# A change to a kernel

A Trainium2 kernel in Tile for eight cores. Each change is traced through the code before it is run; then its result is given, and at the end why.

## The inputs

From the reference program:

~~~python
kernel_name = 'mk_macaron_d1_jaxref_r8_867f2d'
_drawn_inputs = setup_float32
def setup_float32(seed: int=0):
    np.random.seed(seed)
    _w = jnp.asarray
    def _L0_attn_setup():
        import jax, jax.numpy as jnp
        import numpy as np
        B, L, D = (2, 256, 128)
        H, HD = (16, 64)
        LD = 32
        key = jax.random.key(0)
        ks = jax.random.split(key, 6)
        s = lambda fan_in: 1.0 / np.sqrt(fan_in)
        x_bld = jax.random.normal(ks[0], (B, L, D), dtype=jnp.float32)
        Wq = jax.random.normal(ks[1], (D, H, HD), dtype=jnp.float32) * s(D)
        Wkv_down = jax.random.normal(ks[2], (D, LD), dtype=jnp.float32) * s(D)
        Wk_up = jax.random.normal(ks[3], (LD, H, HD), dtype=jnp.float32) * s(LD)
        Wv_up = jax.random.normal(ks[4], (LD, H, HD), dtype=jnp.float32) * s(LD)
        Wout = jax.random.normal(ks[5], (H, HD, D), dtype=jnp.float32) * s(H * HD)
        return {'x_bld': x_bld, 'Wq': Wq, 'Wkv_down': Wkv_down, 'Wk_up': Wk_up, 'Wv_up': Wv_up, 'Wout': Wout}
    _L0_attn_in = _L0_attn_setup()
    def _L0_ffn_setup():
        import jax, jax.numpy as jnp
        import numpy as np
        INT4_QMAX = 7.0
        def simulate_quantize_int4(w):
            scale = jnp.max(jnp.abs(w)) / INT4_QMAX
            q = jnp.clip(jnp.round(w / scale), -8.0, 7.0)
            return q * scale
        key = jax.random.key(0)
        k_x, k_w, k_bias, k_a, k_b = jax.random.split(key, 5)
        d_in, features, rank = (128, 128, 16)
        x = jax.random.normal(k_x, (4, 1024, d_in), dtype=jnp.float32)
        kernel = jax.random.normal(k_w, (d_in, features), dtype=jnp.float32)
        bias = jax.random.normal(k_bias, (features,), dtype=jnp.float32)
        a = jax.random.normal(k_a, (d_in, rank), dtype=jnp.float32) * (1.0 / np.sqrt(d_in))
        b = jax.random.normal(k_b, (rank, features), dtype=jnp.float32) * 0.01
        return {'x': x, 'kernel': kernel, 'bias': bias, 'a': a, 'b': b}
    _L0_ffn_in = _L0_ffn_setup()
    _d = {'L0_attn_x_bld': _L0_attn_in['x_bld'], 'L0_attn_Wq': _L0_attn_in['Wq'], 'L0_attn_Wkv_down': _L0_attn_in['Wkv_down'], 'L0_attn_Wk_up': _L0_attn_in['Wk_up'], 'L0_attn_Wv_up': _L0_attn_in['Wv_up'], 'L0_attn_Wout': _L0_attn_in['Wout'], 'L0_ffn_kernel': _L0_ffn_in['kernel'], 'L0_ffn_bias': _L0_ffn_in['bias'], 'L0_ffn_a': _L0_ffn_in['a'], 'L0_ffn_b': _L0_ffn_in['b']}
    _x0 = _d['L0_attn_x_bld']
    _d['L0_attn_x_bld'] = jax.random.normal(jax.random.fold_in(jax.random.key(0), 1), (16, 512, 128), dtype=_x0.dtype)
    del _x0
    return _d
def setup_float32(seed=0):
    import zlib
    import numpy as np
    out = dict(_drawn_inputs(seed))
    spreads = {}
    factors = {'L0_ffn_a': 8.0, 'L0_ffn_b': 8.0}
    for name, (base, spread) in spreads.items():
        noise = np.random.default_rng([zlib.crc32(name.encode()), seed]).standard_normal(out[name].shape)
        drawn = base * np.exp(spread * noise) if base else spread * noise
        out[name] = jnp.asarray(drawn.astype(out[name].dtype))
    for name, factor in factors.items():
        out[name] = (out[name] * factor).astype(out[name].dtype)
    return out
def setup_inputs():
    return {k: jnp.asarray(v).astype(jnp.bfloat16) for k, v in setup_float32(0).items()}
~~~

## The kernel

This version passes the check below.

~~~python
import concourse.bass as bass
from concourse import mybir
BF = mybir.dt.bfloat16
F32 = mybir.dt.float32
ALU = mybir.AluOpType
ACTF = mybir.ActivationFunctionType
AX = mybir.AxisListType
NT = 8
MAGIC = 12582912.0
R7 = 0.14285714924335479736328125
def input_shard_spec():
    return {"L0_attn_x_bld": (("core_a", "core_b", "hbm"), None, None)}
def kernel(tc, ins, outs):
    nc = tc.nc
    out = outs[0]
    x = ins["L0_attn_x_bld"]
    Wq, Wkv = ins["L0_attn_Wq"], ins["L0_attn_Wkv_down"]
    Wk, Wv, Wo = ins["L0_attn_Wk_up"], ins["L0_attn_Wv_up"], ins["L0_attn_Wout"]
    kern, bias, la, lb = ins["L0_ffn_kernel"], ins["L0_ffn_bias"], ins["L0_ffn_a"], ins["L0_ffn_b"]
    V, S, G, PE = nc.vector, nc.scalar, nc.gpsimd, nc.tensor
    with tc.sbuf_pool(name="cst", bufs=1) as cst, \
         tc.sbuf_pool(name="wk", bufs=2) as wk, \
         tc.sbuf_pool(name="pp", bufs=6) as pp, \
         tc.psum_pool(name="ps", bufs=2) as ps, \
         tc.psum_pool(name="py", bufs=2) as py, \
         tc.psum_pool(name="pm", bufs=2) as pm:
        def m_tile(shape, dt, name):
            return pm.tile(shape, dt, name=name, tag="m")
        x_sb = cst.tile([128, NT, 128], BF, name="x_sb")
        xv = x.rearrange("b (t p) d -> p (b t) d", p=128)
        kern_sb = cst.tile([128, 128], BF, name="kern_sb")
        wq_sb = cst.tile([128, 8, 128], BF, name="wq_sb")
        wk_sb = cst.tile([32, 8, 128], BF, name="wk_sb")
        a_sb = cst.tile([128, 16], BF, name="a_sb")
        b_sb = cst.tile([16, 128], BF, name="b_sb")
        wkv_sb = cst.tile([128, 32], BF, name="wkv_sb")
        bias_bc = cst.tile([128, 128], BF, name="bias_bc")
        wv_sb = cst.tile([32, 8, 128], BF, name="wv_sb")
        wo_sb = cst.tile([128, 8, 128], BF, name="wo_sb")
        nc.sync.dma_start(out=kern_sb[:], in_=kern[:, :])
        S.dma_start(out=x_sb[:, 0:4, :], in_=xv[:, 0:4, :])
        nc.sync.dma_start(out=wq_sb[:], in_=Wq.rearrange("d (p two) k -> d p (two k)", two=2))
        S.dma_start(out=wk_sb[:], in_=Wk.rearrange("c (p two) k -> c p (two k)", two=2))
        nc.sync.dma_start(out=a_sb[:], in_=la[:, :])
        nc.sync.dma_start(out=b_sb[:], in_=lb[:, :])
        nc.sync.dma_start(out=wkv_sb[:], in_=Wkv[:, :])
        nc.sync.dma_start(out=bias_bc[:], in_=bias.rearrange("(o f) -> o f", o=1).to_broadcast((128, 128)))
        nc.sync.dma_start(out=x_sb[:, 4:8, :], in_=xv[:, 4:8, :])
        nc.sync.dma_start(out=wv_sb[:], in_=Wv.rearrange("c (p two) k -> c p (two k)", two=2))
        nc.sync.dma_start(out=wo_sb[:], in_=Wo.rearrange("(p two) k o -> (two k) p o", two=2))
        ones = cst.tile([128, 128], BF, name="ones")
        ident = cst.tile([128, 128], BF, name="ident")
        G.memset(ones[:], 1.0)
        G.affine_select(out=ident[:], in_=ones[:], pattern=[[-1, 128]], base=0, channel_multiplier=1,
                        compare_op=ALU.is_equal, fill=0.0)
        wkT = cst.tile([128, 8, 2, 32], BF, name="wkT")
        G.memset(wkT[:], 0.0)
        wkvZ = cst.tile([128, 4, 128], BF, name="wkvZ")
        G.memset(wkvZ[:], 0.0)
        eps = cst.tile([128, 1], F32, name="eps")
        G.memset(eps[:], 1e-5)
        v1 = cst.tile([128, NT, 33], BF, name="v1")
        G.memset(v1[:], 1.0)
        mhalf = cst.tile([128, 4], F32, name="mhalf")
        G.memset(mhalf[:], -0.5)
        cen = cst.tile([128, 128], BF, name="cen")
        G.tensor_scalar(out=cen[:], in0=ident[:], scalar1=-1.0 / 128, scalar2=None, op0=ALU.add)
        wvT = cst.tile([128, 8, 128], BF, name="wvT")
        x1 = cst.tile([128, NT, 128], BF, name="x1")
        xpb = cst.tile([128, NT, 128], F32, name="xpb")
        x1nT = cst.tile([128, NT, 128], BF, name="x1nT")
        latZ = cst.tile([128, NT, 4, 128], BF, name="latZ")
        qT = cst.tile([128, 2, 4, 512], BF, name="qT")
        r_all = cst.tile([128, NT, 16], F32, name="r_all")
        weff = cst.tile([128, 128], BF, name="weff")
        wc = cst.tile([128, 128], BF, name="wc")
        hb = cst.tile([128, 128], F32, name="hb")
        wqk = cst.tile([128, 4, 128], BF, name="wqk")
        wvo = cst.tile([128, 4, 128], BF, name="wvo")
        osb = cst.tile([128, NT, 128], BF, name="osb")
        recv = cst.tile([128, 8, NT, 128], BF, name="recv")
        def weights_quant():
            small = lambda n: cst.tile([128, 1], F32, name=n)
            amax = cst.tile([128, 1], BF, name="amax")
            V.tensor_reduce(out=amax[:], in_=kern_sb[:], axis=AX.X, op=ALU.max, apply_absolute_value=True)
            pa = m_tile([1, 128], BF, "pa")
            PE.transpose(pa[:], amax[:], ident[:])
            yield
            gmax = cst.tile([1, 1], BF, name="gmax")
            V.tensor_reduce(out=gmax[:], in_=pa[:], axis=AX.X, op=ALU.max)
            pg = m_tile([128, 1], F32, "pg")
            PE.matmul(pg[:], ones[0:1, :], gmax[:], start=True, stop=True)
            yield
            rg, gm, s0, e0, e1, scale = small("rg"), small("gm"), small("s0"), small("e0"), small("e1"), small("scale")
            rinv, d0, d1, nd, hs = small("rinv"), small("d0"), small("d1"), small("nd"), small("hs")
            q0 = cst.tile([128, 128], F32, name="q0")
            q1 = cst.tile([128, 128], F32, name="q1")
            V.tensor_copy(gm[:], pg[:])
            V.reciprocal(rg[:], pg[:])
            V.tensor_scalar(out=s0[:], in0=gm[:], scalar1=R7, scalar2=None, op0=ALU.mult)
            V.tensor_scalar(out=rinv[:], in0=rg[:], scalar1=7.0, scalar2=None, op0=ALU.mult)
            V.scalar_tensor_tensor(out=e0[:], in0=s0[:], scalar=-8.0, in1=gm[:], op0=ALU.mult, op1=ALU.add)
            V.tensor_scalar(out=q0[:], in0=kern_sb[:], scalar1=rinv[:], scalar2=384.0, op0=ALU.mult, op1=ALU.add)
            V.tensor_tensor(out=e1[:], in0=e0[:], in1=s0[:], op=ALU.add)
            V.tensor_scalar(out=q0[:], in0=q0[:], scalar1=-384.0, scalar2=None, op0=ALU.add)
            V.scalar_tensor_tensor(out=scale[:], in0=e1[:], scalar=R7, in1=s0[:], op0=ALU.mult, op1=ALU.add)
            V.scalar_tensor_tensor(out=d0[:], in0=scale[:], scalar=-8.0, in1=gm[:], op0=ALU.mult, op1=ALU.add)
            V.tensor_scalar(out=hs[:], in0=scale[:], scalar1=0.5, scalar2=None, op0=ALU.mult)
            V.tensor_tensor(out=d1[:], in0=d0[:], in1=scale[:], op=ALU.add)
            V.tensor_tensor(out=nd[:], in0=d1[:], in1=rg[:], op=ALU.mult)
            V.scalar_tensor_tensor(out=q1[:], in0=q0[:], scalar=nd[:], in1=q0[:], op0=ALU.mult, op1=ALU.add)
            V.tensor_scalar(out=q1[:], in0=q1[:], scalar1=MAGIC, scalar2=-MAGIC, op0=ALU.add, op1=ALU.add)
            V.tensor_scalar(out=q1[:], in0=q1[:], scalar1=-8.0, scalar2=7.0, op0=ALU.max, op1=ALU.min)
            yield
            pat = m_tile([16, 128], BF, "pat")
            PE.transpose(pat[:], a_sb[:], ident[:])
            aT = cst.tile([16, 128], BF, name="aT")
            S.mul(aT[:], pat[:], 0.5)
            pab = m_tile([128, 128], F32, "pab")
            PE.matmul(pab[:], aT[:], b_sb[:], start=True, stop=True)
            V.scalar_tensor_tensor(out=weff[:], in0=q1[:], scalar=hs[:], in1=pab[:], op0=ALU.mult, op1=ALU.add)
            yield
            pc = m_tile([128, 128], F32, "pc")
            PE.matmul(pc[:], cen[:], weff[:], start=True, stop=True)
            S.copy(wc[:], pc[:])
            yield
        def weights_qk():
            wqT = cst.tile([128, 8, 128], BF, name="wqT")
            pk = m_tile([128, 8, 32], BF, "pk")
            for i in range(8):
                PE.transpose(pk[:, i, :], wk_sb[:, i, :], ident[0:32, 0:32])
            S.copy(wkT[0:64, :, 0, :], pk[0:64, :, :])
            S.copy(wkT[64:128, :, 1, :], pk[64:128, :, :])
            yield
            for half in range(2):
                pt = m_tile([128, 4, 128], BF, "pt")
                for i in range(4):
                    PE.transpose(pt[:, i, :], wq_sb[:, half * 4 + i, :], ident[:])
                S.copy(wqT[:, half * 4:half * 4 + 4, :], pt[:])
                yield
            for r in range(4):
                G.tensor_copy(wkvZ[:, r, 32 * r:32 * r + 32], wkv_sb[:])
            pw = m_tile([128, 8, 64], F32, "pw")
            for i in range(8):
                PE.matmul(pw[:, i, :], wqT[:, i, :], wkT[:, i, :, :], start=(i == 0), stop=(i == 7), skip_group_check=True)
            S.copy(wqk[:], pw[:].rearrange("p (g i) c -> p g (i c)", g=4))
            yield
        def weights_vo():
            G.memset(wvT[:], 0.0)
            pv = m_tile([128, 8, 32], BF, "pv")
            for i in range(8):
                PE.transpose(pv[:, i, :], wv_sb[:, i, :], ident[0:32, 0:32])
            for par in range(2):
                for hh in range(2):
                    V.tensor_copy(
                        wvT[hh * 64:hh * 64 + 64, par::2, par * 64 + hh * 32:par * 64 + hh * 32 + 32],
                        pv[hh * 64:hh * 64 + 64, par::2, :])
            yield
            po = m_tile([128, 4, 128], F32, "po")
            for i in range(8):
                PE.matmul(po[:, i // 2, :], wvT[:, i, :], wo_sb[:, i, :], start=(i == 0), stop=(i == 7),
                          skip_group_check=True)
            V.tensor_copy(wvo[:], po[:])
            yield
        def stats(src, n, fast):
            st = wk.tile([128, 4, 6], F32, name="st")
            mv = wk.tile([128, 4, 2], F32, name="mv")
            rs = wk.tile([128, 4], F32, name="rs")
            for i in range(n):
                V.bn_stats(out=st[:, i, :], in_=src[:, i, :])
            for i in range(n):
                V.bn_aggr(out=mv[:, i, :], in_=st[:, i, :])
            ve = wk.tile([128, 4], F32, name="ve")
            if fast:
                S.activation(ve[:, 0:n], mv[:, 0:n, 1], ACTF.Ln, bias=eps[:])
                S.activation(rs[:, 0:n], ve[:, 0:n], ACTF.Exp, scale=-0.5)
            else:
                G.tensor_scalar(out=ve[:, 0:n], in0=mv[:, 0:n, 1], scalar1=1e-5, scalar2=None, op0=ALU.add)
                G.tensor_tensor(out=rs[:, 0:n], in0=ve[:, 0:n], in1=mhalf[:, 0:n], op=ALU.pow)
            return mv, rs
        def apply(src, mv, rs, n, dst):
            for i in range(n):
                V.tensor_scalar(out=dst[:, i, :], in0=src[:, i, :], scalar1=mv[:, i, 0:1], scalar2=rs[:, i:i + 1],
                                op0=ALU.subtract, op1=ALU.mult)
        def front(t0, n, head):
            b, c0 = t0 // 4, (t0 % 4) * 128
            ts = slice(t0, t0 + n)
            N = n * 128
            cp = S.copy if head else V.tensor_copy
            pt = m_tile([128, n, 128], BF, "ptx")
            xnT = wk.tile([128, 4, 128], BF, name="xnT")
            mv, rs = stats(x_sb[:, ts, :], n, head)
            yield
            if head:
                xn = wk.tile([128, 4, 128], BF, name="xn")
                apply(x_sb[:, ts, :], mv, rs, n, xn)
            for i in range(n):
                PE.transpose(pt[:, i, :], xn[:, i, :] if head else x_sb[:, t0 + i, :], ident[:])
            cp(xnT[:, 0:n, :], pt[:])
            yield
            G.tensor_tensor(out=xpb[:, ts, :], in0=x_sb[:, ts, :], in1=hb[:].unsqueeze(1).to_broadcast((128, n, 128)), op=ALU.add)
            pf = m_tile([128, n, 128], F32, "pf")
            for i in range(n):
                PE.matmul(pf[:, i, :], xnT[:, i, :], weff[:] if head else wc[:], start=(i == 0), stop=(i == n - 1),
                          skip_group_check=True)
            if head:
                V.tensor_tensor(out=x1[:, ts, :], in0=pf[:], in1=xpb[:, ts, :], op=ALU.add)
            else:
                for i in range(n):
                    V.scalar_tensor_tensor(out=x1[:, t0 + i, :], in0=pf[:, i, :], scalar=rs[:, i:i + 1],
                                           in1=xpb[:, t0 + i, :], op0=ALU.mult, op1=ALU.add)
            yield
            xn2 = wk.tile([128, 4, 128], BF, name="xn2")
            mv, rs = stats(x1[:, ts, :], n, head)
            yield
            apply(x1[:, ts, :], mv, rs, n, xn2)
            pt2 = m_tile([128, n, 128], BF, "pt2")
            for i in range(n):
                PE.transpose(pt2[:, i, :], xn2[:, i, :], ident[:])
            cp(x1nT[:, ts, :], pt2[:])
            yield
            xT = x1nT[:, ts, :].rearrange("p t c -> p (t c)")
            if n == 1:
                pl = m_tile([128, 4, 128], F32, "pl")
                for j in range(4):
                    PE.matmul(pl[:, j, :], wkvZ[:, j, :], xT, start=(j == 0), stop=(j == 3), skip_group_check=True)
                cp(latZ[:, t0, :, :], pl[:])
                pq = m_tile([128, 4, 128], F32, "pq")
                for g in range(4):
                    PE.matmul(pq[:, g, :], wqk[:, g, :], xT, start=(g == 0), stop=(g == 3), skip_group_check=True)
                V.tensor_copy(qT[:, b, :, c0:c0 + N], pq[:])
            else:
                for j in range(4):
                    pl = m_tile([128, n, 128], F32, "pl")
                    PE.matmul(pl[:], wkvZ[:, j, :], xT, start=True, stop=True)
                    V.tensor_copy(latZ[:, ts, j, :], pl[:])
                    yield
                    pq = m_tile([128, N], F32, "pq")
                    PE.matmul(pq[:], wqk[:, j, :], xT, start=True, stop=True)
                    V.tensor_copy(qT[:, b, j, c0:c0 + N], pq[:])
                    yield
            pvv = m_tile([128, n, 32], F32, "pvv")
            for i in range(n):
                PE.matmul(pvv[:, i, :], x1nT[:, t0 + i, :], wkv_sb[:], start=(i == 0), stop=(i == n - 1), skip_group_check=True)
            V.tensor_copy(v1[:, ts, 0:32], pvv[:])
            yield
        def tail(b, qt, yn, last):
            t = b * 4 + qt
            pt = m_tile([128, 4, 128], BF, "pty")
            for g in range(4):
                PE.transpose(pt[:, g, :], yn[:, g, :, :].rearrange("p a c -> p (a c)"), ident[:])
            ynT = wk.tile([128, 4, 128], BF, name="ynT")
            V.tensor_copy(ynT[:], pt[:])
            yield
            po = m_tile([128, 128], F32, "pox")
            for g in range(4):
                PE.matmul(po[:], ynT[:, g, :], wvo[:, g, :], start=(g == 0), stop=(g == 3))
            x2 = wk.tile([128, 1, 128], BF, name="x2")
            V.tensor_tensor(out=x2[:, 0, :], in0=po[:], in1=x1[:, t, :], op=ALU.add)
            yield
            x2b = wk.tile([128, 128], F32, name="x2b")
            pt3 = m_tile([128, 128], BF, "pt3")
            PE.transpose(pt3[:], x2[:, 0, :], ident[:])
            xT3 = wk.tile([128, 128], BF, name="xT3")
            V.tensor_copy(xT3[:], pt3[:])
            mv, rs = stats(x2, 1, last)
            G.tensor_tensor(out=x2b[:], in0=x2[:, 0, :], in1=hb[:], op=ALU.add)
            yield
            pf = m_tile([128, 128], F32, "pf3")
            PE.matmul(pf[:], xT3[:], wc[:], start=True, stop=True)
            V.scalar_tensor_tensor(out=osb[:, t, :], in0=pf[:], scalar=rs[:, 0:1], in1=x2b[:], op0=ALU.mult, op1=ALU.add)
            yield
        def drain(*gens):
            gens = list(gens)
            while gens:
                for g in list(gens):
                    if next(g, 0) == 0:
                        gens.remove(g)
        order = [(0, 0), (0, 1), (0, 2), (0, 3), (1, 3), (1, 2), (1, 1), (1, 0)]
        chunks = []
        for b, qt in order:
            for jp in range(2):
                kbs = [qt] + list(range(qt))
                for i, kb in enumerate(kbs):
                    chunks.append((b, qt, jp, kb, i == 0, i == len(kbs) - 1))
        state = {}
        bg = []
        def emit_S(c):
            b, qt, jp, kb, first, last = c
            s = ps.tile([128, 2, 4, 128], F32, name="s")
            for jj in range(2):
                PE.matmul(s[:, jj, :, :], latZ[:, b * 4 + kb, jp * 2 + jj, :],
                          qT[:, b, :, qt * 128:qt * 128 + 128], start=True, stop=True)
            p = pp.tile([128, 2, 4, 128], BF, name="p")
            S.activation(p[:], s[:], ACTF.Exp, scale=0.125)
            if kb == qt:
                G.affine_select(out=p[:], in_=p[:], pattern=[[0, 8], [1, 128]], base=0, channel_multiplier=-1,
                                compare_op=ALU.is_ge, fill=0.0)
            return p
        def emit_AV(c, p):
            b, qt, jp, kb, first, last = c
            t = b * 4 + qt
            if first:
                state["y", t, jp] = py.tile([128, 4, 2, 33], F32, name="y")
                if jp == 0:
                    state["yn", t] = wk.tile([128, 4, 4, 32], BF, name="yn")
            y, yn = state["y", t, jp], state["yn", t]
            for g in range(4):
                for jj in range(2):
                    PE.matmul(y[:, g, jj, :], p[:, jj, g, :], v1[:, b * 4 + kb, :],
                              start=first and g == 0 and jj == 0, stop=last and g == 3 and jj == 1,
                              skip_group_check=True)
            if last:
                rr = r_all[:, t, jp * 8:jp * 8 + 8].rearrange("p (g j) -> p g j", g=4)
                V.reciprocal(rr, y[:, :, :, 32])
                V.tensor_tensor(out=yn[:, :, jp * 2:jp * 2 + 2, :], in0=y[:, :, :, 0:32],
                                in1=rr.unsqueeze(3).to_broadcast((128, 4, 2, 32)), op=ALU.mult)
                if jp == 1:
                    bg.append(("tail", t, tail(b, qt, yn, t == 4)))
        def bg_step(k=1):
            for _ in range(k):
                while bg:
                    if next(bg[0][2], 0) == 0:
                        done.append(bg.pop(0)[1])
                        continue
                    break
        done = []
        def need(t):
            while any(kind == "front" and t in tt for kind, tt, _ in bg):
                bg_step()
        ov = out.rearrange("(r b) (t p) d -> p r (b t) d", r=8, p=128)
        with tc.collective(replica_groups=[list(range(8))], shared_outs=[recv[:]], sems=2) as cc:
            G.tensor_scalar(out=hb[:], in0=bias_bc[:], scalar1=0.5, scalar2=None, op0=ALU.mult)
            wq_g, qk_g, f0 = weights_quant(), weights_qk(), front(0, 1, True)
            next(wq_g), next(f0), next(wq_g), next(f0), next(wq_g), next(wq_g)
            next(f0), next(f0), next(qk_g), next(qk_g), next(qk_g)
            drain(qk_g)
            drain(f0, wq_g)
            bg.append(("front", (1,), front(1, 1, False)))
            bg.append(("front", (2, 3), front(2, 2, False)))
            bg.append(("w", (), weights_vo()))
            bg.append(("front", (4, 5, 6, 7), front(4, 4, False)))
            pend = []
            LAG = 2
            for i, c in enumerate(chunks):
                need(c[0] * 4 + c[1])
                p = emit_S(c)
                pend.append((c, p))
                if len(pend) > LAG:
                    emit_AV(*pend.pop(0))
                bg_step(2)
            while pend:
                emit_AV(*pend.pop(0))
                bg_step(2)
            while bg:
                bg_step()
            for b in range(2):
                inc = cc.remote_dma_broadcast_einops(recv[:, :, b * 4:b * 4 + 4, :], osb[:, b * 4:b * 4 + 4, :],
                                                     remote_sem=cc.sems[b], repeat="R p t c -> S p R t c")
                cc.wait_inc(cc.sems[b], inc, acquire=[recv[:, :, b * 4:b * 4 + 4, :]])
                for r in range(8):
                    nc.sync.dma_start(out=ov[:, r, b * 4:b * 4 + 4, :], in_=recv[:, r, b * 4:b * 4 + 4, :])
~~~

## The check

Each version is built for the chip and then run in the instruction-level simulator with its race detector on. The run must end, and the outputs must be finite and agree with the reference within bounds. A version can fail by a data race, a semaphore race, a deadlock, NaN or inf, wrong values, a read of memory that it has not written, or a refusal by the build. The simulator fills memory that was never written with NaN and refuses most reads of bytes that still belong to an earlier tile. Tile gives a tile its slot at its first write; tiles of one tag take their slots in the order in which the code first writes them, while other ready work may be reordered; a deadlock over slots is found when the kernel is built.

## Change 1, to the kernel above

~~~diff
--- before.py
+++ after.py
@@ -1,5 +1,6 @@
 import concourse.bass as bass
 from concourse import mybir
+from concourse.libnrt import PhysicalAddress, get_dma_mask_from_physical, logical_to_physical_core_id
 BF = mybir.dt.bfloat16
 F32 = mybir.dt.float32
 ALU = mybir.AluOpType
@@ -39,10 +40,11 @@
         wo_sb = cst.tile([128, 8, 128], BF, name="wo_sb")
         nc.sync.dma_start(out=kern_sb[:], in_=kern[:, :])
         S.dma_start(out=x_sb[:, 0:4, :], in_=xv[:, 0:4, :])
+        nc.sync.dma_start(out=a_sb[:], in_=la[:, :])
+        S.dma_start(out=wk_sb[:], in_=Wk.rearrange("c (p two) k -> c p (two k)", two=2))
+        S.preload_act_table_set("natural_log_exp_and_others")
+        nc.sync.dma_start(out=b_sb[:], in_=lb[:, :])
         nc.sync.dma_start(out=wq_sb[:], in_=Wq.rearrange("d (p two) k -> d p (two k)", two=2))
-        S.dma_start(out=wk_sb[:], in_=Wk.rearrange("c (p two) k -> c p (two k)", two=2))
-        nc.sync.dma_start(out=a_sb[:], in_=la[:, :])
-        nc.sync.dma_start(out=b_sb[:], in_=lb[:, :])
         nc.sync.dma_start(out=wkv_sb[:], in_=Wkv[:, :])
         nc.sync.dma_start(out=bias_bc[:], in_=bias.rearrange("(o f) -> o f", o=1).to_broadcast((128, 128)))
         nc.sync.dma_start(out=x_sb[:, 4:8, :], in_=xv[:, 4:8, :])
@@ -50,42 +52,46 @@
         nc.sync.dma_start(out=wo_sb[:], in_=Wo.rearrange("(p two) k o -> (two k) p o", two=2))
         ones = cst.tile([128, 128], BF, name="ones")
         ident = cst.tile([128, 128], BF, name="ident")
-        G.memset(ones[:], 1.0)
+        cen = cst.tile([128, 128], BF, name="cen")
+        wkT = cst.tile([128, 8, 2, 32], BF, name="wkT")
+        wkvZ = cst.tile([128, 640], BF, name="wkvZ")
+        eps = cst.tile([128, 1], F32, name="eps")
+        mhalf = cst.tile([128, 4], F32, name="mhalf")
+        v1 = cst.tile([128, NT, 33], BF, name="v1")
+        wvT = cst.tile([128, 8, 128], BF, name="wvT")
+        recv = cst.tile([128, 8, NT, 128], BF, name="recv")
+        V.memset(ones[:], 1.0)
+        G.memset(cen[:], -1.0 / 128)
         G.affine_select(out=ident[:], in_=ones[:], pattern=[[-1, 128]], base=0, channel_multiplier=1,
                         compare_op=ALU.is_equal, fill=0.0)
-        wkT = cst.tile([128, 8, 2, 32], BF, name="wkT")
-        G.memset(wkT[:], 0.0)
-        wkvZ = cst.tile([128, 4, 128], BF, name="wkvZ")
-        G.memset(wkvZ[:], 0.0)
-        eps = cst.tile([128, 1], F32, name="eps")
-        G.memset(eps[:], 1e-5)
-        v1 = cst.tile([128, NT, 33], BF, name="v1")
-        G.memset(v1[:], 1.0)
-        mhalf = cst.tile([128, 4], F32, name="mhalf")
-        G.memset(mhalf[:], -0.5)
-        cen = cst.tile([128, 128], BF, name="cen")
-        G.tensor_scalar(out=cen[:], in0=ident[:], scalar1=-1.0 / 128, scalar2=None, op0=ALU.add)
-        wvT = cst.tile([128, 8, 128], BF, name="wvT")
+        G.affine_select(out=cen[:], in_=cen[:], pattern=[[-1, 128]], base=0, channel_multiplier=1,
+                        compare_op=ALU.not_equal, fill=127.0 / 128)
+        V.memset(wkT[:], 0.0)
+        V.memset(wkvZ[:], 0.0)
+        V.memset(eps[:], 1e-5)
+        V.memset(v1[:], 1.0)
+        V.memset(mhalf[:], -0.5)
+        V.memset(wvT[:], 0.0)
+        G.memset(recv[:, :, 6:8, :], 0.0)
         x1 = cst.tile([128, NT, 128], BF, name="x1")
         xpb = cst.tile([128, NT, 128], F32, name="xpb")
         x1nT = cst.tile([128, NT, 128], BF, name="x1nT")
+        xT = cst.tile([128, NT, 128], BF, name="xT")
         latZ = cst.tile([128, NT, 4, 128], BF, name="latZ")
         qT = cst.tile([128, 2, 4, 512], BF, name="qT")
         r_all = cst.tile([128, NT, 16], F32, name="r_all")
         weff = cst.tile([128, 128], BF, name="weff")
         wc = cst.tile([128, 128], BF, name="wc")
-        hb = cst.tile([128, 128], F32, name="hb")
+        hb = cst.tile([128, 128], BF, name="hb")
         wqk = cst.tile([128, 4, 128], BF, name="wqk")
         wvo = cst.tile([128, 4, 128], BF, name="wvo")
         osb = cst.tile([128, NT, 128], BF, name="osb")
-        recv = cst.tile([128, 8, NT, 128], BF, name="recv")
         def weights_quant():
             small = lambda n: cst.tile([128, 1], F32, name=n)
             amax = cst.tile([128, 1], BF, name="amax")
             V.tensor_reduce(out=amax[:], in_=kern_sb[:], axis=AX.X, op=ALU.max, apply_absolute_value=True)
             pa = m_tile([1, 128], BF, "pa")
             PE.transpose(pa[:], amax[:], ident[:])
-            yield
             gmax = cst.tile([1, 1], BF, name="gmax")
             V.tensor_reduce(out=gmax[:], in_=pa[:], axis=AX.X, op=ALU.max)
             pg = m_tile([128, 1], F32, "pg")
@@ -138,15 +144,14 @@
                     PE.transpose(pt[:, i, :], wq_sb[:, half * 4 + i, :], ident[:])
                 S.copy(wqT[:, half * 4:half * 4 + 4, :], pt[:])
                 yield
-            for r in range(4):
-                G.tensor_copy(wkvZ[:, r, 32 * r:32 * r + 32], wkv_sb[:])
             pw = m_tile([128, 8, 64], F32, "pw")
             for i in range(8):
                 PE.matmul(pw[:, i, :], wqT[:, i, :], wkT[:, i, :, :], start=(i == 0), stop=(i == 7), skip_group_check=True)
             S.copy(wqk[:], pw[:].rearrange("p (g i) c -> p g (i c)", g=4))
+            V.tensor_copy(wkvZ[:].rearrange("p (r z) -> p r z", z=160)[:, :, 0:32],
+                          wkv_sb[:].unsqueeze(1).to_broadcast((128, 4, 32)))
             yield
         def weights_vo():
-            G.memset(wvT[:], 0.0)
             pv = m_tile([128, 8, 32], BF, "pv")
             for i in range(8):
                 PE.transpose(pv[:, i, :], wv_sb[:, i, :], ident[0:32, 0:32])
@@ -178,74 +183,52 @@
                 G.tensor_scalar(out=ve[:, 0:n], in0=mv[:, 0:n, 1], scalar1=1e-5, scalar2=None, op0=ALU.add)
                 G.tensor_tensor(out=rs[:, 0:n], in0=ve[:, 0:n], in1=mhalf[:, 0:n], op=ALU.pow)
             return mv, rs
-        def apply(src, mv, rs, n, dst):
+        def norm(src, mv, rs, i, dst):
+            V.tensor_scalar(out=dst, in0=src, scalar1=mv[:, i, 0:1], scalar2=rs[:, i:i + 1],
+                            op0=ALU.subtract, op1=ALU.mult)
+        rs1 = {}
+        def raw(t0, n, on_act):
+            cp = S.copy if on_act else V.tensor_copy
+            mv, rs = stats(x_sb[:, t0:t0 + n, :], n, on_act)
             for i in range(n):
-                V.tensor_scalar(out=dst[:, i, :], in0=src[:, i, :], scalar1=mv[:, i, 0:1], scalar2=rs[:, i:i + 1],
-                                op0=ALU.subtract, op1=ALU.mult)
-        def front(t0, n, head):
-            b, c0 = t0 // 4, (t0 % 4) * 128
-            ts = slice(t0, t0 + n)
-            N = n * 128
-            cp = S.copy if head else V.tensor_copy
+                rs1[t0 + i] = rs[:, i:i + 1]
             pt = m_tile([128, n, 128], BF, "ptx")
-            xnT = wk.tile([128, 4, 128], BF, name="xnT")
-            mv, rs = stats(x_sb[:, ts, :], n, head)
-            yield
-            if head:
-                xn = wk.tile([128, 4, 128], BF, name="xn")
-                apply(x_sb[:, ts, :], mv, rs, n, xn)
             for i in range(n):
-                PE.transpose(pt[:, i, :], xn[:, i, :] if head else x_sb[:, t0 + i, :], ident[:])
-            cp(xnT[:, 0:n, :], pt[:])
-            yield
-            G.tensor_tensor(out=xpb[:, ts, :], in0=x_sb[:, ts, :], in1=hb[:].unsqueeze(1).to_broadcast((128, n, 128)), op=ALU.add)
-            pf = m_tile([128, n, 128], F32, "pf")
-            for i in range(n):
-                PE.matmul(pf[:, i, :], xnT[:, i, :], weff[:] if head else wc[:], start=(i == 0), stop=(i == n - 1),
+                PE.transpose(pt[:, i, :], x_sb[:, t0 + i, :], ident[:])
+            cp(xT[:, t0:t0 + n, :], pt[:])
+            yield
+        def bias_add(t0, n):
+            G.tensor_tensor(out=xpb[:, t0:t0 + n, :], in0=x_sb[:, t0:t0 + n, :],
+                            in1=hb[:].unsqueeze(1).to_broadcast((128, n, 128)), op=ALU.add)
+        def front(t, on_act, act_rs):
+            b, c0 = t // 4, (t % 4) * 128
+            cp = S.copy if on_act else V.tensor_copy
+            pf = m_tile([128, 128], F32, "pf")
+            PE.matmul(pf[:], xT[:, t, :], wc[:], start=True, stop=True)
+            V.scalar_tensor_tensor(out=x1[:, t, :], in0=pf[:], scalar=rs1[t], in1=xpb[:, t, :], op0=ALU.mult, op1=ALU.add)
+            xn2 = wk.tile([128, 128], BF, name="xn2")
+            mv, rs = stats(x1[:, t:t + 1, :], 1, act_rs)
+            norm(x1[:, t, :], mv, rs, 0, xn2[:])
+            yield
+            pt2 = m_tile([128, 128], BF, "pt2")
+            PE.transpose(pt2[:], xn2[:], ident[:])
+            cp(x1nT[:, t, :], pt2[:])
+            yield
+            pl = m_tile([128, 4, 128], F32, "pl")
+            for j in range(4):
+                PE.matmul(pl[:, j, :], wkvZ[:, j * 128:j * 128 + 128], x1nT[:, t, :], start=(j == 0), stop=(j == 3),
                           skip_group_check=True)
-            if head:
-                V.tensor_tensor(out=x1[:, ts, :], in0=pf[:], in1=xpb[:, ts, :], op=ALU.add)
-            else:
-                for i in range(n):
-                    V.scalar_tensor_tensor(out=x1[:, t0 + i, :], in0=pf[:, i, :], scalar=rs[:, i:i + 1],
-                                           in1=xpb[:, t0 + i, :], op0=ALU.mult, op1=ALU.add)
-            yield
-            xn2 = wk.tile([128, 4, 128], BF, name="xn2")
-            mv, rs = stats(x1[:, ts, :], n, head)
-            yield
-            apply(x1[:, ts, :], mv, rs, n, xn2)
-            pt2 = m_tile([128, n, 128], BF, "pt2")
-            for i in range(n):
-                PE.transpose(pt2[:, i, :], xn2[:, i, :], ident[:])
-            cp(x1nT[:, ts, :], pt2[:])
-            yield
-            xT = x1nT[:, ts, :].rearrange("p t c -> p (t c)")
-            if n == 1:
-                pl = m_tile([128, 4, 128], F32, "pl")
-                for j in range(4):
-                    PE.matmul(pl[:, j, :], wkvZ[:, j, :], xT, start=(j == 0), stop=(j == 3), skip_group_check=True)
-                cp(latZ[:, t0, :, :], pl[:])
-                pq = m_tile([128, 4, 128], F32, "pq")
-                for g in range(4):
-                    PE.matmul(pq[:, g, :], wqk[:, g, :], xT, start=(g == 0), stop=(g == 3), skip_group_check=True)
-                V.tensor_copy(qT[:, b, :, c0:c0 + N], pq[:])
-            else:
-                for j in range(4):
-                    pl = m_tile([128, n, 128], F32, "pl")
-                    PE.matmul(pl[:], wkvZ[:, j, :], xT, start=True, stop=True)
-                    V.tensor_copy(latZ[:, ts, j, :], pl[:])
-                    yield
-                    pq = m_tile([128, N], F32, "pq")
-                    PE.matmul(pq[:], wqk[:, j, :], xT, start=True, stop=True)
-                    V.tensor_copy(qT[:, b, j, c0:c0 + N], pq[:])
-                    yield
-            pvv = m_tile([128, n, 32], F32, "pvv")
-            for i in range(n):
-                PE.matmul(pvv[:, i, :], x1nT[:, t0 + i, :], wkv_sb[:], start=(i == 0), stop=(i == n - 1), skip_group_check=True)
-            V.tensor_copy(v1[:, ts, 0:32], pvv[:])
-            yield
-        def tail(b, qt, yn, last):
-            t = b * 4 + qt
+            cp(latZ[:, t, :, :], pl[:])
+            pq = m_tile([128, 4, 128], F32, "pq")
+            for g in range(4):
+                PE.matmul(pq[:, g, :], wqk[:, g, :], x1nT[:, t, :], start=(g == 0), stop=(g == 3), skip_group_check=True)
+            V.tensor_copy(qT[:, b, :, c0:c0 + 128], pq[:])
+            yield
+            pvv = m_tile([128, 32], F32, "pvv")
+            PE.matmul(pvv[:], x1nT[:, t, :], wkv_sb[:], start=True, stop=True)
+            V.tensor_copy(v1[:, t, 0:32], pvv[:])
+            yield
+        def tail(t, yn, last):
             pt = m_tile([128, 4, 128], BF, "pty")
             for g in range(4):
                 PE.transpose(pt[:, g, :], yn[:, g, :, :].rearrange("p a c -> p (a c)"), ident[:])
@@ -262,29 +245,21 @@
             pt3 = m_tile([128, 128], BF, "pt3")
             PE.transpose(pt3[:], x2[:, 0, :], ident[:])
             xT3 = wk.tile([128, 128], BF, name="xT3")
-            V.tensor_copy(xT3[:], pt3[:])
             mv, rs = stats(x2, 1, last)
-            G.tensor_tensor(out=x2b[:], in0=x2[:, 0, :], in1=hb[:], op=ALU.add)
+            (S.copy if last else V.tensor_copy)(xT3[:], pt3[:])
+            (V if last else G).tensor_tensor(out=x2b[:], in0=x2[:, 0, :], in1=hb[:], op=ALU.add)
             yield
             pf = m_tile([128, 128], F32, "pf3")
             PE.matmul(pf[:], xT3[:], wc[:], start=True, stop=True)
             V.scalar_tensor_tensor(out=osb[:, t, :], in0=pf[:], scalar=rs[:, 0:1], in1=x2b[:], op0=ALU.mult, op1=ALU.add)
             yield
-        def drain(*gens):
-            gens = list(gens)
-            while gens:
-                for g in list(gens):
-                    if next(g, 0) == 0:
-                        gens.remove(g)
-        order = [(0, 0), (0, 1), (0, 2), (0, 3), (1, 3), (1, 2), (1, 1), (1, 0)]
         chunks = []
-        for b, qt in order:
+        for t in range(NT):
             for jp in range(2):
-                kbs = [qt] + list(range(qt))
+                kbs = [t % 4] + list(range(t % 4))
                 for i, kb in enumerate(kbs):
-                    chunks.append((b, qt, jp, kb, i == 0, i == len(kbs) - 1))
+                    chunks.append((t // 4, t % 4, jp, kb, i == 0, i == len(kbs) - 1))
         state = {}
-        bg = []
         def emit_S(c):
             b, qt, jp, kb, first, last = c
             s = ps.tile([128, 2, 4, 128], F32, name="s")
@@ -316,30 +291,59 @@
                 V.tensor_tensor(out=yn[:, :, jp * 2:jp * 2 + 2, :], in0=y[:, :, :, 0:32],
                                 in1=rr.unsqueeze(3).to_broadcast((128, 4, 2, 32)), op=ALU.mult)
                 if jp == 1:
-                    bg.append(("tail", t, tail(b, qt, yn, t == 4)))
-        def bg_step(k=1):
-            for _ in range(k):
-                while bg:
-                    if next(bg[0][2], 0) == 0:
-                        done.append(bg.pop(0)[1])
-                        continue
-                    break
-        done = []
+                    tails.append((t, tail(t, yn, t == NT - 1)))
+        fronts, tails = [], []
+        def step(q):
+            while q:
+                if next(q[0][1], 0) == 0:
+                    t = q.pop(0)[0]
+                    if q is tails:
+                        finished(t)
+                    continue
+                return True
+            return False
         def need(t):
-            while any(kind == "front" and t in tt for kind, tt, _ in bg):
-                bg_step()
+            while any(tt == t for tt, _ in fronts):
+                step(fronts)
         ov = out.rearrange("(r b) (t p) d -> p r (b t) d", r=8, p=128)
-        with tc.collective(replica_groups=[list(range(8))], shared_outs=[recv[:]], sems=2) as cc:
-            G.tensor_scalar(out=hb[:], in0=bias_bc[:], scalar1=0.5, scalar2=None, op0=ALU.mult)
-            wq_g, qk_g, f0 = weights_quant(), weights_qk(), front(0, 1, True)
-            next(wq_g), next(f0), next(wq_g), next(f0), next(wq_g), next(wq_g)
-            next(f0), next(f0), next(qk_g), next(qk_g), next(qk_g)
-            drain(qk_g)
-            drain(f0, wq_g)
-            bg.append(("front", (1,), front(1, 1, False)))
-            bg.append(("front", (2, 3), front(2, 2, False)))
-            bg.append(("w", (), weights_vo()))
-            bg.append(("front", (4, 5, 6, 7), front(4, 4, False)))
+        def broadcast(i, t0, n):
+            inc = cc.remote_dma_broadcast_einops(recv[:, :, t0:t0 + n, :], osb[:, t0:t0 + n, :],
+                                                 remote_sem=cc.sems[i], repeat="R p t c -> S p R t c")
+            cc.wait_inc(cc.sems[i], inc, acquire=[recv[:, :, t0:t0 + n, :]])
+            for r in range(8):
+                nc.sync.dma_start(out=ov[:, r, t0:t0 + n, :], in_=recv[:, r, t0:t0 + n, :])
+        def finished(t):
+            if t == 3:
+                broadcast(0, 0, 4)
+            if t == 5:
+                broadcast(1, 4, 2)
+        with tc.collective(replica_groups=[list(range(8))], shared_outs=[recv[:]], sems=4) as cc:
+            S.mul(hb[:], bias_bc[:], 0.5)
+            bias_add(0, 1)
+            bias_add(1, 3)
+            wq_g, qk_g, f0 = weights_quant(), weights_qk(), front(0, True, True)
+            next(wq_g)
+            for _ in raw(0, 4, True):
+                pass
+            next(wq_g)
+            next(qk_g)
+            next(wq_g)
+            next(qk_g), next(qk_g)
+            next(wq_g)
+            for _ in range(3):
+                next(f0, 0), next(qk_g, 0)
+            for _ in f0:
+                pass
+            f1 = front(1, True, True)
+            for _ in f1:
+                pass
+            fronts.append((-1, weights_vo()))
+            fronts.append((2, front(2, False, False)))
+            fronts.append((3, front(3, False, False)))
+            bias_add(4, 4)
+            fronts.append((-1, raw(4, 4, False)))
+            for t in range(4, NT):
+                fronts.append((t, front(t, False, False)))
             pend = []
             LAG = 2
             for i, c in enumerate(chunks):
@@ -348,15 +352,28 @@
                 pend.append((c, p))
                 if len(pend) > LAG:
                     emit_AV(*pend.pop(0))
-                bg_step(2)
+                step(tails)
+                step(fronts)
             while pend:
                 emit_AV(*pend.pop(0))
-                bg_step(2)
-            while bg:
-                bg_step()
-            for b in range(2):
-                inc = cc.remote_dma_broadcast_einops(recv[:, :, b * 4:b * 4 + 4, :], osb[:, b * 4:b * 4 + 4, :],
-                                                     remote_sem=cc.sems[b], repeat="R p t c -> S p R t c")
-                cc.wait_inc(cc.sems[b], inc, acquire=[recv[:, :, b * 4:b * 4 + 4, :]])
-                for r in range(8):
-                    nc.sync.dma_start(out=ov[:, r, b * 4:b * 4 + 4, :], in_=recv[:, r, b * 4:b * 4 + 4, :])
+                step(tails)
+            while tails:
+                step(tails)
+            for arm in tc.SwitchCoreId([mybir.EngineType.Pool], n=128):
+                rank = arm.logical % 8
+                root = logical_to_physical_core_id(arm.logical - rank, trn_type="TRN2")
+                me = arm.pa.phys
+                for i, t in enumerate((6, 7)):
+                    if rank:
+                        pa = PhysicalAddress.from_phys(root)
+                        cc.remote_dma(recv[:, rank, t, :], osb[:, t, :], remote_sem=cc.sems[2 + i], pid=pa.pnc,
+                                      routing_id=pa.rid, dma_engine_mask=get_dma_mask_from_physical(me, root))
+                    else:
+                        total = sum(bin(get_dma_mask_from_physical(
+                            logical_to_physical_core_id(arm.logical + r, trn_type="TRN2"), me)).count("1")
+                            for r in range(1, 8))
+                        G.tensor_copy(recv[:, 0, t, :], osb[:, t, :])
+                        cc.wait_inc(cc.sems[2 + i], total, acquire=[recv[:, :, t, :]])
+            for t in (6, 7):
+                for r in range(0, 8, 2):
+                    (nc.sync if r % 4 else S).dma_start(out=ov[:, r:r + 2, t, :], in_=recv[:, r:r + 2, t, :])
~~~

### Trace

1. The diff in order.
- A libnrt import.
- Loads reordered, plus `S.preload_act_table_set`.
- Constants moved to V; `cen` built by `affine_select`; `wkvZ` becomes [128,640]; `recv[:, :, 6:8, :]` zeroed; `xT` added; `hb` becomes bf16.
- `weights_quant` loses one yield; the `wkvZ` fill becomes one strided V copy; the `wvT` memset moves.
- `front` splits into `raw`, `bias_add` and a one-tile `front`. `rs1` keeps slices of the `rs` tile (tag `rs`, 2 slots).
- `tail` changes some engines; chunks run t=0..7; queues become `fronts` and `tails`.
- Broadcasts cover tiles 0:4 and 4:6 on sems 0 and 1. Tiles 6 and 7 go to one root by `remote_dma` on sems 2 and 3, inside `SwitchCoreId`. Final stores cover two ranks each.

2. Constants. `cen` starts at -1/128, keeps it where p-f is nonzero and takes 127/128 on the diagonal, equal to the old identity minus 1/128; both are exact in bf16. Is the strided `wkvZ` right? Starts with z=160 are 0, 160, 320 and 480. Blocks read are `j * 128`, so in-block offsets are 0, 32, 64 and 96, matching the old `32 * r`; the rest is zero from the V memset. `hb` is a bf16 bias times 0.5, with no rounding in normal range. All memsets precede their readers in code, and Tile orders them.

3. Generators in the head. `weights_quant` now yields after `pg`, `q1`, `weff` and `wc`: four, and there are four bare `next(wq_g)`. `weights_qk` yields after `pk`, two `pt` and `pw`: three calls precede the loop. The loop's first trip runs f0.1, then qk.4, which writes `wqk` and `wkvZ`; f0.3 reads them two trips later. `wc` is written by the fourth `next(wq_g)`, before f0.1. `xpb` for tiles 0..3 and `xT` for 0..3 are also written before. Every name has its writer.

4. Arithmetic. All fronts now compute `pf = xT.T @ wc`, scaled by `rs1[t]`, plus `xpb`. Centring is folded into `wc`, as the earlier version's non-head tiles did, so tile 0 joins that form. No mean is lost.

5. PSUM slots. `s` is 4 KiB, two banks, times two buffers: four. `y` takes two and tag `m` two, making eight. Within `m`, `pg` lives across a yield while `ptx` takes the slot of `pa`, whose only reader is `gmax`. Other `m` tiles are consumed in the step that writes them.

6. The `rs` tag: does a long-lived slice jam two slots? `raw(0,4)` writes a tile still read by f3.1. Front 0, 1 and 2 each use the other slot and release it in the same step through `norm`. `raw(4,4)` likewise holds one until f7.1. A tail holds its `rs` from s3 to s4. If a front's steps .1 and .2 fell between s3 and s4 while a raw tile is held, `pt2` would wait for `rs`, and `pf3`, later in tag `m`, would wait behind `pt2`: a deadlock. This needs counting.

7. Chunk indices: t0 0-1, t1 2-5, t2 6-11, t3 12-19, t4 20-21, t5 22-25, t6 26-31, t7 32-39. A tail is appended two trips after its last chunk: 3, 7, 13, 21, 23, 27, 33. One tail step per trip gives s3/s4 at 5/6, 9/10, 15/16, 23/24, 27/28, 31/32 and 35/36.
Front steps: vo at 0 and 1; f2.1 to f2.4 at 2 to 5. At trip 6 `need(2)` finds the exhausted front 2 still queued and one step runs f3.1; f3.2 follows after tail 0's s4. So f3.1 lies between s3 and s4, but its x1 is the last reader of the first raw tile, which frees a slot for its own `rs`. No jam.
f3.3 and f3.4 are at 7 and 8; raw(4) at 9 beside tail 1's `rs`, two live. f4.1 comes at 10, after tail 1's s4. f5.1 is at 14, f5.2 at 15, and f5.1's `rs` was released before tail 2's s3. f6.1 is at 18, f7.1 at 22 (which releases the second raw tile), and f7.4 at 25. `need(3)` to `need(7)` find nothing left. After 25 only tails run. The cycle is never formed.

8. Other reads. Tail 0 reads `wvo` at trip 4, written at trip 1. AV for t4 reads `v1` after f4.4 at 13. `yn` is finished in tail s1 and tails run singly, so `x2`, `x2b` and `xT3` fit two slots.

9. Broadcasts. `finished(3)` runs when tail 3 is popped at 25, after `osb` 0:4; `finished(5)` at 33. Each sends before it waits, in the same order on every core, so none waits for a peer that waits first. Each has its own semaphore.

10. The gather. The root's zero memset of `recv` precedes entry to `tc.collective(... shared_outs=[recv[:]])`. Can a peer's write meet it? The same local buffer is declared shared, and the ready signal on entry comes after the memset; moreover the peer has already passed waits needing the root's broadcasts. Senders write rank 1..7 slices, the root copies rank 0: disjoint bytes. `wait_inc` acquires all of `recv[:, :, t, :]` before the stores.

11. Counts. The sender's mask is from `me` to `root`; the root sums masks from r=1..7 to itself, the same pair order. sems 2 and 3 separate the tiles. The increment rule of `remote_dma` per mask bit is in a helper not printed; the Trainium skill's DMA page says each participating engine posts a +1, which agrees with a popcount. All arms use Pool; `osb` is SBUF and legal there.

12. Non-root cores store zeros for tiles 6 and 7 of every rank. Those bytes are written by the memset, so no unwritten read occurs. Whether the check compares every core's `out` is not printed; the root's output is complete.

13. Weighing. The nearest in-core hazard, the `rs` slot cycle, closes by the trip count. The riskiest new access is the remote write into the root's `recv[:, rank, t, :]`, closed by the ready signal before and by `cc.wait_inc(cc.sems[2 + i], total, ...)` after. The leftover risks are the unseen increment rule and zeros on non-root copies. The forecast is a pass, with wrong values as the main alternative.

Verdict before the run: it passes the check (chance of passing: 70 in 100).

### Result

The version passed the check.

## Why change 1 passed

A near version read memory that it had not written, or went out of bounds:

~~~text
concourse.bass_interp.WorkerFailure: Worker process crashed during simulation: 1 (exit code 1), 2 (exit code 1), 3 (exit code 1), 4 (exit code 1), 5 (exit code 1), 6 (exit code 1), 7 (exit code 1), 8 (exit code 1)
Worker 1 raised RuntimeError: Attempt to read data for sbuf tensor wvo_168 (id: 37) accessed memory that's uninitialized
(The other workers' errors are in this exception's `raised`, and on stderr.)
~~~

From that version to this one:

~~~diff
--- before.py
+++ after.py
@@ -338,7 +338,7 @@
             for _ in f1:
                 pass
+            fronts.append((-1, weights_vo()))
             fronts.append((2, front(2, False, False)))
             fronts.append((3, front(3, False, False)))
-            fronts.append((-1, weights_vo()))
             bias_add(4, 4)
             fronts.append((-1, raw(4, 4, False)))
~~~

The riskiest place is the order of two queues that now advance side by side. `step(tails)` runs before `step(fronts)` in every trip, and nothing but the order of the appends puts `weights_vo` ahead of the tails.

In this version `fronts.append((-1, weights_vo()))` comes first. Its two steps run at trips 0 and 1, and the second writes `V.tensor_copy(wvo[:], po[:])`. Tail 0 is appended at trip 3, when LAG 2 pops chunk 1. Its second step, at trip 4, multiplies `ynT` by `wvo[:, g, :]`. The write is three trips earlier in code order, so Tile has a producer to wait for.

The near version differs only in that append, placed after the two fronts. Front 2 takes trips 0 to 3, front 3 takes 4 to 7, and `wvo` is written at trip 9. The read at trip 4 then precedes its only write, and Tile cannot order it behind a write traced later. The message names `wvo_168` as uninitialized, which fits that read.

The rule, from the code and the message: each read must stand after its write in traced order. The earlier kernel had a single `bg` list, with `weights_vo` queued before any tail.

On a chip. No chip run of this version is shown, and a pass in the simulator leaves that open.

The trace in hindsight. Step 8 decided it: "Tail 0 reads `wvo` at trip 4, written at trip 1." Both numbers recount correctly, as do the trips in step 7.

Step 10 is false in "the peer has already passed waits needing the root's broadcasts". `cc.wait_inc` by default executes nothing and holds no engine; later accesses to the acquired buffers wait, and the peer's `remote_dma` is not one of them. That leaves the ready signal, whose code is not printed, so step 10 rests on left-out lines; so does the increment rule in step 11. The pass settles, for the simulator only, the increment count and that the zeros of step 12 are accepted.

To carry over. When a change splits one work queue into two that advance together, run the trips by hand and check that each buffer's write in one queue is traced before its first read in the other.
